# A change to a kernel

A Trainium2 kernel in raw Bass. Each change is traced through the code before it is run; then its result is given, and at the end why.

## The kernel

This version passes the check below. Parts that the changes do not touch are left out, as marked.

~~~python
import itertools
from contextlib import ExitStack
import concourse.bass as bass
from concourse import mybir
ALU = mybir.AluOpType
ACT = mybir.ActivationFunctionType
AX = mybir.AxisListType
F32 = mybir.dt.float32
F32R = mybir.dt.float32r
BF16 = mybir.dt.bfloat16
U16 = mybir.dt.uint16
I32 = mybir.dt.int32
P = 128
B, L, D = 4, 512, 512
KT = D // P
QT = L // P
HD = 64
# ... lines 18 to 25 left out
INTER = 1376
IT = (INTER + P - 1) // P
LUT = 16
TW = 2 * KT * P + D
LUT_COLS = 2 * KT * INTER + IT * D
LUT_CHUNKS = 32
LC = LUT_COLS // LUT_CHUNKS
HID = 4 * D
HT = HID // P
Q_COLS = KT * 2 * HID + HT * D
# ... lines 36 to 40 left out
class Shared:
    def __init__(self, nc):
        self.nc = nc
        self.open = []
    def begin(self):
        self.open.append((ExitStack(), []))
    def semaphore(self, name):
        ctx, used = self.open[-1]
        used.append(ctx.enter_context(self.nc.semaphore(name)))
        return used[-1]
    def clear_old(self, sp):
        for sem in self.open[0][1]:
            sp.sem_clear(sem)
    def drop_old(self):
        self.open.pop(0)[0].close()
def stand(s, engine):
    engine.sem_inc(s.stood, 1)
# ... lines 58 to 77 left out
def first_attention(s, xT_hi, xT_lo):
    nc = s.nc
    with ExitStack() as ctx:
        sb = lambda name, shape, dt=F32: ctx.enter_context(nc.sbuf_tensor(name, shape, dt))
        sem = lambda name: s.semaphore(name)
        raw = sb("b_raw", [P, KT * GW])
        wq = [sb(f"b_wq_{n}", [P, KT, GW], F32R) for n in ("hi", "lo")]
        wo = [sb(f"b_wo_{n}", [P, NPAIR, D], F32R) for n in ("hi", "lo")]
# ... lines 86 to 98 left out
        pT = [sb(f"b_pT_{n}", [P, 2, L], F32R) for n in ("hi", "lo")]
        o32 = sb("b_o32", [P, L])
        o = [sb(f"b_o_{n}", [P, NPAIR, L], F32R) for n in ("hi", "lo")]
# ... lines 102 to 157 left out
        t_ready = sem("b_t_ready")
        t_hi = sem("b_t_hi")
        t_lo = sem("b_t_lo")
# ... lines 161 to 185 left out
        def _(sp):
# ... lines 187 to 190 left out
            def stack_queries(block_index, pair):
                lo, hi = slice(0, HD), slice(HD, P)
# ... lines 193 to 195 left out
            def stack_keys(block_index, par):
                lo, hi = slice(0, HD), slice(HD, P)
# ... lines 198 to 244 left out
            lo, hi = slice(0, HD), slice(HD, P)
# ... lines 246 to 259 left out
        def _(pe):
# ... lines 261 to 361 left out
            def scores(g, b, st, before):
# ... lines 363 to 376 left out
                for bank, t in zip(banks, tiles):
                    lo = max(0, t - 1) * P
# ... lines 379 to 446 left out
        def _(pool):
# ... lines 448 to 490 left out
            def weight_rest(count, part, whi, wlo):
                pool.wait_ge(raw_hi, count)
                nc.gpsimd.tensor_tensor(wlo, part, whi.bitcast(F32), ALU.subtract).then_inc(raw_lo, 1)
# ... lines 494 to 557 left out
        def _(act):
            def rope_evacuate(r, v_read):
# ... lines 560 to 564 left out
                nc.scalar.copy(rope_x[:], s.M[:]).then_inc(rope_in, 1)
# ... lines 566 to 593 left out
            def exponentials(g, b, st, before):
# ... lines 595 to 597 left out
                if c == 0 and (before or h >= 2):
                    act.wait_ge(t_ready, 4 * (GQ * u + h) - 4)
# ... lines 600 to 613 left out
            def weight_split(count, part, whi):
                act.wait_ge(raw_in, 16 * count)
                nc.scalar.copy(whi, part).then_inc(raw_hi, 1)
            def unit(g, b, before, this):
                u = B * g + b
                full, half = slice(0, P), slice(0, HD)
                for st in range(STEPS):
# ... lines 621 to 628 left out
                    if this if st >= 3 else before:
                        j = STEPS * u + st - 3
                        for i in range(2):
                            act.wait_ge(t_ready, 2 * j + 1 + i)
                            nc.scalar.copy(pT[0][:, i, :], s.T[:, i, :]).then_inc(t_hi, 1)
# ... lines 634 to 663 left out
            def turned_high(b, tiles=range(KT)):
                for kt in tiles:
                    n = KT * b + kt
                    act.wait_ge(xt_ready, n + 1)
                    nc.scalar.copy(xT_hi[:, kt, L * b:L * (b + 1)], turn_banks[n % nturn]).then_inc(xt_hi, 1)
# ... lines 669 to 673 left out
            nc.scalar.copy(ident_bf[:], s.ident[:]).then_inc(window_cast, 1)
# ... lines 675 to 693 left out
        def _(dve):
# ... lines 695 to 728 left out
            def normalise(pair):
                dve.wait_ge(rb_m, pair + 1)
                dve.wait_ge(o_add, 2 * pair + 2)
                nc.vector.tensor_tensor(o32[:], o32[:], s.M[:], ALU.mult).then_inc(o_norm, 1)
# ... lines 733 to 740 left out
            def v_split(v_index, par):
# ... lines 742 to 745 left out
                nc.vector.tensor_tensor(v[:, par, :, HD:P], mv, v[:, par, :, 0:HD].bitcast(F32),
                                        ALU.subtract).then_inc(v_done, 1)
            def unit(g, b, before, this):
                u = B * g + b
                full, half = slice(0, P), slice(0, HD)
                for st in range(STEPS):
# ... lines 752 to 755 left out
                    if this if st >= 3 else before:
                        for i in range(2):
                            dve.wait_ge(t_hi, 2 * (STEPS * u + st - 3) + 1 + i)
                            nc.vector.tensor_tensor(pT[1][:, i, :], s.T[:, i, :], pT[0][:, i, :].bitcast(F32),
                                                    ALU.subtract).then_inc(t_lo, 1)
# ... lines 761 to 809 left out
            def turned_low(b, tiles=range(KT)):
                for kt in tiles:
                    n = KT * b + kt
                    cols = slice(L * b, L * (b + 1))
                    dve.wait_ge(xt_hi, n + 1)
                    nc.vector.tensor_tensor(xT_lo[:, kt, cols], turn_banks[n % nturn], xT_hi[:, kt, cols].bitcast(F32),
                                            ALU.subtract).then_inc(xt_lo, 1)
# ... lines 817 to 831 left out
            nc.vector.tensor_tensor(first_l, first_x, first_h.bitcast(F32), ALU.subtract).then_inc(first_lo, 1)
            for b in range(2, B):
                turned_low(b)
            pairs = lut[:].rearrange("p (j two) -> p j two", two=2)
            nc.vector.tensor_tensor(lut_step[:], pairs[:, :, 1], pairs[:, :, 0], ALU.subtract).then_inc(lut_diff, 1)
# ... lines 837 to 839 left out
            for g in range(1, NKV):
                for b in range(B):
# ... lines 842 to 852 stand in the diff
        self.dev = sb("dev", [P, QT])
        self.rstd = sb("rstd", [P, QT])
        self.stats_done = sem("stats_done")
        self.mv_done = sem("mv_done")
        self.var_done = sem("var_done")
# ... lines 858 to 864 stand in the diff
def norm_stats(s, n, x_of, b, dve, half=None):
    nc = s.nc
    tiles = range(QT) if half is None else range(QT // 2 * half, QT // 2 * (half + 1))
    for t in tiles:
        nc.vector.bn_stats(n.stats[:, t, :], x_of(t)).then_inc(n.stats_done, 1)
    for t in tiles:
        dve.wait_ge(n.stats_done, QT * b + t + 1)
        stand(s, dve)
        nc.vector.bn_aggr(n.mv[:, t, :], n.stats[:, t, :]).then_inc(n.mv_done, 1)
    if half != 0:
        dve.wait_ge(n.mv_done, QT * b + QT)
        nc.vector.tensor_scalar(n.var[:], n.mv[:, :, 1], EPS, None, ALU.add).then_inc(n.var_done, 1)
def norm_apply(s, n, x_of, xn, b, dve, half=None):
    nc = s.nc
    if half != 1:
        dve.wait_ge(n.dev_done, b + 1)
        nc.vector.reciprocal(n.rstd[:], n.dev[:]).then_inc(n.rstd_done, 1)
        dve.wait_ge(n.rstd_done, b + 1)
    for t in range(QT) if half is None else range(QT // 2 * half, QT // 2 * (half + 1)):
        nc.vector.tensor_scalar(xn[:, t, :], x_of(t), n.mv[:, t, 0:1], n.rstd[:, t:t + 1],
                                ALU.subtract, ALU.mult).then_inc(n.xn_done, 1)
def norm_vector(s, n, x_of, xn, b, dve):
    norm_stats(s, n, x_of, b, dve)
# ... lines 888 to 905 stand in the diff
def transpose_tensor(s, n, xn, b, pe, tiles=range(KT)):
    nc = s.nc
    pe.wait_ge(n.xn_done, QT * b + QT)
    for kt in tiles:
        if kt >= 2:
            pe.wait_ge(n.t_lo, KT * b + kt - 1)
        for t in range(QT):
            last = nc.tensor.transpose(s.T[:, kt % 2, P * t:P * (t + 1)], xn[:, t, P * kt:P * (kt + 1)], s.ident[:])
        last.then_inc(n.t_ready, 1)
def transpose_scalar(s, n, xT, b, act):
    for kt in range(KT):
        act.wait_ge(n.t_ready, KT * b + kt + 1)
        s.nc.scalar.copy(xT[0][:, kt, :], s.T[:, kt % 2, :]).then_inc(n.t_hi, 1)
def transpose_vector(s, n, xT, b, dve, tiles=range(KT)):
    for kt in tiles:
        dve.wait_ge(n.t_hi, KT * b + kt + 1)
        s.nc.vector.tensor_tensor(xT[1][:, kt, :], s.T[:, kt % 2, :], xT[0][:, kt, :].bitcast(F32),
                                  ALU.subtract).then_inc(n.t_lo, 1)
# ... lines 924 to 929 left out
def pieces_of(b, it):
    n = IT * b + it
    return list(range(PIECES_FROM[n], PIECES_FROM[n + 1])) if 0 <= n < len(PIECES_PER) else []
WQ_PIECES = 8
WQ_COLS = KT * D // WQ_PIECES
def first_ffn(s, whi, wlo, wq_sum):
    nc = s.nc
    w32 = s.w32_d.rearrange("p c n -> p (c n)")
# ... lines 938 to 946 stand in the diff
# ... lines 947 to 952 left out
        w_hi = sem("d_w_hi")
        w_lo = sem("d_w_lo")
# ... lines 955 to 972 left out
# ... lines 973 to 980 stand in the diff
            return slice(TW * it, min(TW * (it + 1), LUT_COLS))
        @block.sync
        def _(sp):
            def load(it):
                sp.dma_start(wlo[:, weights_of(it)].bitcast(F32), w32[:, weights_of(it)]).then_inc(w_in[it % AHEAD], 16)
# ... lines 986 to 1000 left out
            for q in range(Q_PIECES):
                for it in range(IT - AHEAD):
                    if pieces_of(0, it)[0] == q:
                        sp.wait_ge(w_hi, it + 1)
                        load(it + AHEAD)
                if q == pieces_of(1, 0)[0]:
                    sp.dma_start(wq_sum[:], s.w_q_d[0].rearrange("p k n -> p (k n)")).then_inc(wq_in, 16)
# ... lines 1008 to 1017 left out
            for i in range(2):
# ... lines 1019 to 1025 stand in the diff
                    return mm3(nc, out, [(whi[:, c:c + w], wlo[:, c:c + w]) for c in cols],
                               [(xT[0][:, kt, :], xT[1][:, kt, :]) for kt in range(KT)])
                def finish(it):
                    k, c = width(it), TW * it + 2 * KT * width(it)
                    pe.wait_ge(h_lo, IT * b + it + 1)
                    for t in range(QT):
                        tok = slice(P * t, P * (t + 1))
                        last = mm3(nc, s.S[:, t, :], [(h[0][0:k, it % 2, tok], h[1][0:k, it % 2, tok])],
                                   [(whi[0:k, c:c + D], wlo[0:k, c:c + D])], it == 0, it == IT - 1)
                    last.then_inc(down_done, 1)
                def sums(pieces):
                    for q in pieces:
                        if q > 0:
                            pe.wait_ge(q_scaled, q)
                        pe.wait_ge(q_cast, q + 1)
                        nc.tensor.matmul(s.M[:, 0:QP], blocks[:], q_abs[:, q % Q_SLOTS, :],
                                         start=True, stop=True).then_inc(q_sum, 1)
                pe.wait_ge(n.t_lo, KT * b + KT)
                for it in range(IT):
                    w = width(it)
                    pieces = pieces_of(b, it - 1)
                    if b == 0:
                        pe.wait_ge(w_lo, it + 1)
                    project(s.T[0:w, it % 2, :], 0, it).then_inc(gate_ready, 1)
                    sums(pieces[0:1])
                    pe.wait_ge(h_done, IT * b + it)
                    project(s.O[0:w, :], 1, it).then_inc(up_ready, 1)
# ... lines 1053 to 1073 stand in the diff
                cols = weights_of(it)
                pool.wait_ge(w_hi, it + 1)
                nc.gpsimd.tensor_tensor(wlo[:, cols], wlo[:, cols].bitcast(F32), whi[:, cols].bitcast(F32),
                                        ALU.subtract).then_inc(w_lo, 1)
            weight_rest(0)
            weight_rest(1)
            for it in range(2, IT):
                weight_rest(it)
            pool.wait_ge(wq_in, 16)
            for i in range(WQ_PIECES * (GQ - 1)):
# ... lines 1084 to 1087 left out
                nc.gpsimd.tensor_tensor(wq_sum[:, cols], wq_sum[:, cols], wq_part[:], ALU.add).then_inc(wq_added, 1)
        @block.scalar
        def _(act):
            def weight_split(it):
                cols = weights_of(it)
                act.wait_ge(w_in[it % AHEAD], 16 * (it // AHEAD + 1))
# ... lines 1094 to 1100 stand in the diff
                    if IT * b + it > 0:
                        act.wait_ge(h_lo, IT * b + it)
# ... lines 1103 to 1109 stand in the diff
                        if q >= Q_SLOTS:
                            act.wait_ge(q_done, q - Q_SLOTS + 1)
                        nc.scalar.copy(q_w[:, q % Q_SLOTS, :], q_raw[:, q % 4, :])
# ... lines 1113 to 1131 stand in the diff
                                            ALU.mult, ALU.max).then_inc(q_scaled, 1)
                def quantise(q):
# ... lines 1134 to 1143 left out
                    nc.vector.tensor_tensor(t, t, a, ALU.subtract).then_inc(q_step, 1)
# ... lines 1145 to 1149 left out
                for it in range(IT):
# ... lines 1151 to 1155 left out
                    dve.wait_ge(silu_done, IT * b + it + 1)
                    dve.wait_ge(up_ready, IT * b + it + 1)
                    nc.vector.tensor_tensor(silu[0:w, :], silu[0:w, :], s.O[0:w, :], ALU.mult).then_inc(h_done, 1)
                    for q in pieces[1:2]:
                        scale(q)
# ... lines 1161 to 1186 stand in the diff
E_SLOTS = 6
# ... lines 1188 to 1190 left out
def e_projection(n):
# ... lines 1192 to 1194 left out
    g = E_PAIRS * (n // E_STEPS) + j
# ... lines 1196 to 1202 stand in the diff
    at = E_TURNED.get(st)
    return (b + 1, at[1]) if at and at[0] == place else None
def e_out(n):
    b, st = divmod(n, E_STEPS)
# ... lines 1207 to 1210 left out
def second_attention(s, w, pool_of_rows):
    nc = s.nc
# ... lines 1213 to 1220 stand in the diff
        hi = sb("e_hi", [P, L], F32R)
        lo = sb("e_lo", [P, L], F32R)
# ... lines 1223 to 1227 left out
        pT = [sb(f"e_pT_{m}", [P, 2, L], F32R) for m in ("hi", "lo")]
        o = [sb(f"e_o_{m}", [P, E_SLOTS, L], F32R) for m in ("hi", "lo")]
# ... lines 1230 to 1238 left out
        w_hi = sem("e_w_hi")
        w_lo = [sem(f"e_w_lo_{x}") for x in "qkvo"]
# ... lines 1241 to 1258 left out
        t_ready = sem("e_t_ready")
        t_hi = sem("e_t_hi")
        t_lo = sem("e_t_lo")
# ... lines 1262 to 1273 left out
        def _(sp):
# ... lines 1275 to 1284 left out
            sp.wait_ge(w_lo[1], 1)
            sp.dma_start(probs[:, 0], s.w_o_d).then_inc(w_in[2], 16)
            s.clear_old(sp)
            for g in range(B * E_PAIRS):
# ... lines 1289 to 1292 left out
                for head, rows in enumerate((LOW, HIGH)):
                    for to in (LOW, HIGH):
                        dst += [kh[to, g % 2, head, :], kl[to, g % 2, head, :]]
                        srcs += [hi[rows, :], lo[rows, :]]
# ... lines 1297 to 1299 left out
        def _(pe):
            freed = []
            def project(name, g, first, last, bank):
                b, j = divmod(g, E_PAIRS)
# ... lines 1304 to 1310 stand in the diff
                for p in range(first, last):
                    ins = nc.tensor.matmul(bank, *products[p], start=p == 0, stop=p == len(products) - 1)
                if last == len(products):
                    if name == "v":
                        ins.then_inc(vT_ready, 1)
                        freed.append((vT_in, g + 1))
                    else:
# ... lines 1318 to 1330 stand in the diff
                for t in range(QT):
                    last = nc.tensor.transpose(s.M[:, P * t:P * (t + 1)], vT[:, P * t:P * (t + 1)], s.ident[:])
                last.then_inc(v_m, 1)
                freed.append((v_done, g + 1))
            def turn_spread(g):
                pe.wait_ge(*freed.pop())
# ... lines 1337 to 1342 left out
            def project_out(b, t, bank):
                tok = slice(P * t, P * (t + 1))
                if b == 0:
                    pe.wait_ge(w_lo[3], 1)
# ... lines 1347 to 1369 left out
            def transposes(m):
# ... lines 1371 to 1373 left out
                for i in range(2):
                    kt = 2 * c + i
                    if m > 0:
                        pe.wait_ge(t_lo, 2 * m - 1 + i)
# ... lines 1378 to 1380 left out
                    last.then_inc(t_ready, 1)
            def values(m):
# ... lines 1383 to 1388 left out
                for i in range(2):
                    pe.wait_ge(t_lo, 2 * m + 1 + i)
# ... lines 1391 to 1395 left out
            def step(n):
# ... lines 1397 to 1408 left out
                if e_out(n):
                    b, t = e_out(n)
                    pe.wait_ge(*freed.pop())
                    project_out(b, t, s.M[:])
                    freed.append((x_added, QT * b + t + 1))
# ... lines 1414 to 1417 left out
                if e_pair(n, 0, 7) is not None:
# ... lines 1419 to 1432 stand in the diff
                project(name, 0, 0, 12, bank)
            pe.wait_ge(m_in, 1)
            turn_v(0)
            for n in range(E_ALL + 4):
                step(n)
# ... lines 1438 to 1440 left out
        def _(pool):
            def qk_rest(r):
                pool.wait_ge(qk_hi, r + 1)
                nc.gpsimd.tensor_tensor(lo[:], m32, hi[:].bitcast(F32), ALU.subtract).then_inc(qk_lo, 1)
# ... lines 1445 to 1450 left out
            def o_rest(g):
# ... lines 1452 to 1460 stand in the diff
                if e_pair(n, 0, 6) is not None:
# ... lines 1462 to 1468 left out
        def _(act):
            def evacuate(name, g, bank):
# ... lines 1471 to 1482 left out
                if r > 0:
# ... lines 1484 to 1490 stand in the diff
                nc.scalar.activation(nm[:, m % 2, :], mx[:, m % 2, :], ACT.Copy, scale=-SCALE).then_inc(nm_ready, 1)
            def exponentials(m):
                head, c = divmod(m, 2)
                g = head // 2
                if c == 0 and head >= 2:
                    act.wait_ge(t_ready, 4 * head - 4)
                if m % 4 == 0 and g >= 2:
                    act.wait_ge(rden_done, g - 1)
                if c == 0 and head < 2:
                    act.wait_ge(w_lo[2 if head else 3], 1)
# ... lines 1501 to 1520 left out
            def weight_split(i):
# ... lines 1522 to 1530 stand in the diff
                evacuate(name, 0, bank)
            weight_split(3)
            for n in range(E_ALL + 5):
# ... lines 1534 to 1538 left out
                if 0 <= n - 3 < E_ALL:
                    for i in range(2):
                        act.wait_ge(t_ready, 2 * (n - 3) + 1 + i)
                        nc.scalar.copy(pT[0][:, i, :], s.T[:, i, :]).then_inc(t_hi, 1)
                if e_turned(n, "a"):
                    turned_high(*e_turned(n, "a"), s.M[:])
# ... lines 1545 to 1548 left out
                if e_projection(n):
# ... lines 1550 to 1564 stand in the diff
                mv = s.M[:].rearrange("p (t h d) -> p t h d", t=QT, h=2)
# ... lines 1566 to 1570 left out
                nc.vector.tensor_tensor(v[:, g % 2, :, :, HD:P], mv, v[:, g % 2, :, :, 0:HD].bitcast(F32),
                                        ALU.subtract).then_inc(v_done, 1)
# ... lines 1573 to 1590 left out
            def normalise(g):
# ... lines 1592 to 1594 left out
                nc.vector.tensor_tensor(of, of, s.M[:], ALU.mult).then_inc(o_norm, 1)
            def add_output(b, t, bank):
                xt = s.x[:, QT * b + t, :]
# ... lines 1598 to 1620 stand in the diff
            weight_rest(3)
            dve.wait_ge(consts, 5)
            for n in range(E_ALL + 4):
# ... lines 1624 to 1626 left out
                if 0 <= n - 3 < E_ALL:
                    for i in range(2):
                        dve.wait_ge(t_hi, 2 * (n - 3) + 1 + i)
                        nc.vector.tensor_tensor(pT[1][:, i, :], s.T[:, i, :], pT[0][:, i, :].bitcast(F32),
                                                ALU.subtract).then_inc(t_lo, 1)
# ... lines 1632 to 1637 left out
                if e_out(n):
                    add_output(*e_out(n), s.M[:])
                if e_pair(n, 1, -2) is not None:
                    v_split(e_pair(n, 1, -2))
                if e_pair(n, 0, 7) is not None:
# ... lines 1643 to 1649 stand in the diff
TC = 2 * KT * P + D
def last_ffn(s, w):
    nc = s.nc
# ... lines 1653 to 1663 stand in the diff
        square = sb("f_square", [P, L])
# ... lines 1665 to 1688 left out
        block = ctx.enter_context(nc.Block())
        @block.sync
        def _(sp):
            for it in range(HT):
# ... lines 1693 to 1695 left out
                    sp.wait_ge(widened, it - 1)
# ... lines 1697 to 1703 stand in the diff
        @block.tensor
        def _(pe):
            def batch(b, after):
                def project(out, col):
                    for kt in range(KT):
                        lhs = w[:, col + P * kt:col + P * (kt + 1)]
                        nc.tensor.matmul(out, lhs, xT[0][:, kt, :], start=kt == 0, stop=False)
                        last = nc.tensor.matmul(out, lhs, xT[1][:, kt, :], start=False, stop=kt == KT - 1)
                    return last
                def finish(it):
                    pe.wait_ge(h_lo, HT * b + it + 1)
                    rhs = w[:, TC * (it + 1) - D:TC * (it + 1)]
                    for t in range(QT):
                        tok = slice(P * t, P * (t + 1))
                        nc.tensor.matmul(s.S[:, t, :], h[0][:, it % 2, tok], rhs, start=it == 0, stop=False)
# ... lines 1719 to 1725 stand in the diff
                    project(s.T[:, it % 2, :], TC * it).then_inc(gate_ready, 1)
                    pe.wait_ge(h_done, HT * b + it)
                    project(s.O[:], TC * it + KT * P).then_inc(up_ready, 1)
                    if it == 1:
# ... lines 1730 to 1740 stand in the diff
                    last = nc.tensor.matmul(s.M[:, 2 * t:2 * t + 2], squares[:, P * t:P * (t + 1)], ones[:],
# ... lines 1742 to 1755 stand in the diff
                    pool.wait_ge(squares_done, HT * b + it)
                    out = squares if it == 0 else square
                    ins = nc.gpsimd.tensor_tensor(out[:], h32[:, it % 2, :], h32[:, it % 2, :], ALU.mult)
                    ins.then_inc(squared, 1)
                    pool.wait_ge(squared, HT * b + it + 1)
                    if it == 0:
# ... lines 1762 to 1773 stand in the diff
                act.wait_ge(raw_in[it % 2], 16 * (it // 2 + 1))
                nc.scalar.copy(w[:, TC * it:TC * (it + 1)], raw[:, it % 2, :]).then_inc(widened, 1)
            def batch(b, before, after):
                for it in range(HT):
                    if not before and it + 2 < HT:
                        widen(it + 2)
                    act.wait_ge(gate_ready, HT * b + it + 1)
                    nc.scalar.activation(silu[:], s.T[:, it % 2, :], ACT.Silu).then_inc(silu_done, 1)
                    act.wait_ge(h_done, HT * b + it + 1)
# ... lines 1783 to 1801 stand in the diff
        @block.vector
        def _(dve):
            nc.vector.memset(ones[:], 1.0).then_inc(ones_done, 1)
            def batch(b, before, after):
                for it in range(HT):
                    dve.wait_ge(silu_done, HT * b + it + 1)
                    dve.wait_ge(up_ready, HT * b + it + 1)
                    if it >= 2:
                        dve.wait_ge(squares_done, HT * b + it - 1)
                    nc.vector.tensor_tensor(h32[:, it % 2, :], silu[:], s.O[:], ALU.mult).then_inc(h_done, 1)
                    dve.wait_ge(h_hi, HT * b + it + 1)
# ... lines 1813 to 1840 stand in the diff
def build(nc, a, out):
    with ExitStack() as ctx:
# ... lines 1843 to 1847 left out
        s.cos_d, s.sin_d, s.ident_d, s.window_d = a["cos"], a["sin"], a["ident"], a["window"]
# ... lines 1849 to 1851 left out
        s.stood = ctx.enter_context(nc.semaphore("stood"))
        s.S = ctx.enter_context(nc.psum_tensor("S", [P, QT, L], F32))
        s.T = ctx.enter_context(nc.psum_tensor("T", [P, 2, L], F32))
        s.O = ctx.enter_context(nc.psum_tensor("O", [P, L], F32))
        s.M = ctx.enter_context(nc.psum_tensor("M", [P, L], F32))
        s.x = ctx.enter_context(nc.sbuf_tensor("x", [P, B * QT, D], F32))
        s.ident = ctx.enter_context(nc.sbuf_tensor("ident", [P, P], F32))
        with ExitStack() as c:
            xT_hi = c.enter_context(nc.sbuf_tensor("xT_hi", [P, KT, B * L], F32R))
            xT_lo = c.enter_context(nc.sbuf_tensor("xT_lo", [P, KT, B * L], F32R))
# ... lines 1862 to 1881 stand in the diff
    turn = np.concatenate([np.arange(0, 16), np.arange(32, 48), np.arange(16, 32), np.arange(48, 64)])
    heads = i["L0_attn_W_qkv"].reshape(D, (GQ + 2) * NKV, HD)
# ... lines 1884 to 1896 left out
    for it in range(IT):
# ... lines 1898 to 1939 left out
~~~

## The check

Each version is built for the chip and then run in the instruction-level simulator with its race detector on. The run must end, and the outputs must be finite and agree with the reference within bounds. A version can fail by a data race, a semaphore race, a deadlock, NaN or inf, wrong values, a read of memory that it has not written, or a refusal by the build. The simulator fills memory that was never written with NaN and refuses most reads of bytes that still belong to an earlier tile. The race detector takes semaphore waits and drains, with what follows from them, as order. Queue order serves between TensorE's matmuls and transposes, except in the row-tile case below; on another engine it does not order a compute instruction's write after an earlier compute instruction's read, whatever the distance. It also counts as data races, when nothing orders them, two engines on one PSUM bank and 32-partition quadrant, reads included; two matmuls from different row tiles of one tiling mode into one bank and quadrant; and two Pool instructions in which different Q7 cores both read or both write the same 16 partitions, the cores being counted from each operand's start partition. A wait on an engine's compute instruction covers its earlier compute instructions. Most reads of SBUF or PSUM bytes last written under another tensor's name are refused, padding included.

## Change 1, to the kernel above

~~~diff
--- before.py
+++ after.py
@@ -842,11 +842,9 @@
                     unit(g, b, True, True)
             unit(NKV, 0, True, False)
 class Norm:
-    def __init__(self, nc, ctx, name, keeps=True, semaphore=None):
-        self.keeps = keeps
+    def __init__(self, nc, ctx, name):
         sb = lambda n, shape, dt=F32: ctx.enter_context(nc.sbuf_tensor(f"{name}n_{n}", shape, dt))
-        semaphore = semaphore or (lambda n: ctx.enter_context(nc.semaphore(n)))
-        sem = lambda n: semaphore(f"{name}n_{n}")
+        sem = lambda n: ctx.enter_context(nc.semaphore(f"{name}n_{n}"))
         self.stats = sb("stats", [P, QT, 6])
         self.mv = sb("mv", [P, QT, 2])
         self.var = sb("var", [P, QT])
@@ -858,7 +856,6 @@
         self.dev_done = sem("dev_done")
         self.rstd_done = sem("rstd_done")
         self.xn_done = sem("xn_done")
-        self.kept = sem("kept")
         self.t_ready = sem("t_ready")
         self.t_hi = sem("t_hi")
         self.t_lo = sem("t_lo")
@@ -888,18 +885,13 @@
     norm_apply(s, n, x_of, xn, b, dve)
 NORM_IT = 3
 def norm_between(s, n, xn, b, dve, step, x_of=None):
-    x_of = x_of or (lambda t: s.x[:, QT * b + t, :])
+    x_of = x_of or (lambda t: s.x[:, QT * (b % B) + t, :])
     if step in (0, 1):
         norm_stats(s, n, x_of, b, dve, step)
     if step in (3, 4):
-        if step == 3 and n.keeps:
-            dve.wait_ge(n.kept, QT * b)
         norm_apply(s, n, x_of, xn, b, dve, step - 3)
-def norm_keep(s, n, xn, b, pool):
-    for t in range(QT):
-        pool.wait_ge(n.xn_done, QT * b + t + 1)
-        stand(s, pool)
-        s.nc.gpsimd.tensor_copy(s.x[:, QT * b + t, :], xn[:, t, :]).then_inc(n.kept, 1)
+def rows_of(s, b):
+    return s.x[:, QT * (b % B):QT * (b % B + 1), :]
 def norm_scalar(s, n, b, act):
     act.wait_ge(n.var_done, b + 1)
     s.nc.scalar.activation(n.dev[:], n.var[:], ACT.Sqrt).then_inc(n.dev_done, 1)
@@ -938,9 +930,8 @@
     with ExitStack() as ctx:
         sb = lambda name, shape, dt=F32: ctx.enter_context(nc.sbuf_tensor(name, shape, dt))
         sem = lambda name: s.semaphore(name)
-        n = Norm(nc, ctx, "d", keeps=False, semaphore=sem)
+        n, xT = s.norm, s.xT
         wq_part = sb("d_wq_part", [P, WQ_COLS])
-        xT = [sb(f"d_xT_{m}", [P, KT, L], F32R) for m in ("hi", "lo")]
         silu = sb("d_silu", [P, L])
         h = [sb(f"d_h_{m}", [P, 2, L], F32R) for m in ("hi", "lo")]
         q_raw = sb("d_q_raw", [P, 4, QP])
@@ -973,8 +964,6 @@
         wq_part_in = sem("d_wq_part_in")
         wq_added = sem("d_wq_added")
         block = ctx.enter_context(nc.Block())
-        def rows_of(b):
-            return s.x[:, QT * b:QT * (b + 1), :]
         def width(it):
             return min(P, INTER - P * it)
         def weights_of(it):
@@ -1019,7 +1008,7 @@
                 sp.wait_ge(q_out[i], 16 * (Q_PIECES // 2))
         @block.tensor
         def _(pe):
-            def batch(b, after):
+            def batch(b):
                 def project(out, base, it):
                     w = width(it)
                     cols = [TW * it + (base * KT + kt) * w for kt in range(KT)]
@@ -1053,21 +1042,18 @@
                     sums(pieces[1:2])
                     if it == 1:
                         pe.wait_ge(x_added, QT * b)
-                    if after and it == IT - 1:
+                    if it == IT - 1:
                         pe.wait_ge(silu_done, IT * b + IT)
-                        transpose_tensor(s, n, rows_of(b + 1), b + 1, pe, (0, 1))
+                        transpose_tensor(s, n, rows_of(s, b + 1), b + 1, pe, (0, 1))
                     if it >= 1:
                         finish(it - 1)
                     sums(pieces[2:])
-                if after:
-                    transpose_tensor(s, n, rows_of(b + 1), b + 1, pe, (2, 3))
+                transpose_tensor(s, n, rows_of(s, b + 1), b + 1, pe, (2, 3))
                 finish(IT - 1)
             pe.wait_ge(blocks_cast, 1)
-            transpose_tensor(s, n, rows_of(0), 0, pe)
-            batch(0, True)
-            for b in range(1, B - 1):
-                batch(b, True)
-            batch(B - 1, False)
+            transpose_tensor(s, n, rows_of(s, 0), 0, pe)
+            for b in range(B):
+                batch(b)
         @block.gpsimd
         def _(pool):
             def weight_rest(it):
@@ -1094,7 +1080,7 @@
                 nc.scalar.copy(whi[:, cols], wlo[:, cols].bitcast(F32)).then_inc(w_hi, 1)
             act.wait_ge(blocks_in, 16)
             nc.scalar.copy(blocks[:], q_raw[:, 0, 0:P]).then_inc(blocks_cast, 1)
-            def batch(b, after):
+            def batch(b):
                 for it in range(IT):
                     w = width(it)
                     act.wait_ge(gate_ready, IT * b + it + 1)
@@ -1103,7 +1089,7 @@
                     nc.scalar.activation(silu[0:w, :], s.T[0:w, it % 2, :], ACT.Silu).then_inc(silu_done, 1)
                     act.wait_ge(h_done, IT * b + it + 1)
                     nc.scalar.copy(h[0][0:w, it % 2, :], silu[0:w, :]).then_inc(h_hi, 1)
-                    if after and it == IT - 1:
+                    if it == IT - 1:
                         transpose_scalar(s, n, xT, b + 1, act)
                     for q in pieces_of(b, it):
                         act.wait_ge(q_in[q % 4], 16 * (q // 4 + 1))
@@ -1113,19 +1099,17 @@
                         nc.scalar.activation(q_abs[:, q % Q_SLOTS, :], q_raw[:, q % 4, :], ACT.Abs).then_inc(q_cast, 1)
                     if b == 0 and it + 2 < IT:
                         weight_split(it + 2)
-                    if after and it == NORM_IT + 1:
+                    if it == NORM_IT + 1:
                         norm_scalar(s, n, b + 1, act)
             weight_split(0)
             weight_split(1)
             norm_scalar(s, n, 0, act)
             transpose_scalar(s, n, xT, 0, act)
-            batch(0, True)
-            for b in range(1, B - 1):
-                batch(b, True)
-            batch(B - 1, False)
+            for b in range(B):
+                batch(b)
         @block.vector
         def _(dve):
-            def batch(b, after):
+            def batch(b):
                 def scale(q):
                     dve.wait_ge(q_sum, q + 1)
                     nc.vector.tensor_scalar(q_scale[:], s.M[:, 0:QP], 1.0 / GROUP, QUANT_MIN,
@@ -1161,26 +1145,23 @@
                     dve.wait_ge(h_hi, IT * b + it + 1)
                     nc.vector.tensor_tensor(h[1][0:w, it % 2, :], silu[0:w, :], h[0][0:w, it % 2, :].bitcast(F32),
                                             ALU.subtract).then_inc(h_lo, 1)
-                    if after and it == IT - 1:
+                    if it == IT - 1:
                         transpose_vector(s, n, xT, b + 1, dve, (0, 1))
                     for q in pieces[1:2]:
                         quantise(q)
                     for q in pieces[2:]:
                         scale(q)
                         quantise(q)
-                    if after:
-                        norm_between(s, n, rows_of(b + 1), b + 1, dve, it - NORM_IT)
-                if after:
-                    transpose_vector(s, n, xT, b + 1, dve, (2, 3))
+                    norm_between(s, n, rows_of(s, b + 1), b + 1, dve, it - NORM_IT)
+                transpose_vector(s, n, xT, b + 1, dve, (2, 3))
                 dve.wait_ge(down_done, IT * b + IT)
                 for t in range(QT):
                     xt = s.x[:, QT * b + t, :]
                     nc.vector.tensor_tensor(xt, xt, s.S[:, t, :], ALU.add).then_inc(x_added, 1)
-            norm_vector(s, n, lambda t: s.x[:, t, :], rows_of(0), 0, dve)
+            norm_vector(s, n, lambda t: s.x[:, t, :], rows_of(s, 0), 0, dve)
             transpose_vector(s, n, xT, 0, dve)
-            for b in range(B - 1):
-                batch(b, True)
-            batch(B - 1, False)
+            for b in range(B):
+                batch(b)
 E_STEPS = 2 * NKV
 E_ALL = B * E_STEPS
 E_PAIRS = NKV // 2
@@ -1196,7 +1177,7 @@
     return (name, g) if g < B * E_PAIRS else None
 def e_turned(n, place):
     b, st = divmod(n, E_STEPS)
-    if b + 1 >= B:
+    if b >= B:
         return None
     if st == 9 and place == "c":
         return b + 1, 2
@@ -1213,8 +1194,7 @@
     with ExitStack() as ctx:
         sb = lambda name, shape, dt=F32: ctx.enter_context(nc.sbuf_tensor(name, shape, dt))
         sem = lambda name: s.semaphore(name)
-        n_ = Norm(nc, ctx, "e", keeps=False, semaphore=sem)
-        xT = [sb(f"e_xT_{m}", [P, KT, L], F32R) for m in ("hi", "lo")]
+        n_, xT = s.norm, s.xT
         wq_sum = pool_of_rows
         vT, m32 = wq_sum[:, 0:L], wq_sum[:, L:2 * L]
         o32 = wq_sum[:, 2 * L:4 * L].rearrange("p (two n) -> p two n", two=2)
@@ -1304,7 +1284,7 @@
                 i = "qkv".index(name)
                 cols = slice(P * j, P * (j + 1))
                 if first == 0:
-                    pe.wait_ge(n_.t_lo, KT * (b + 1))
+                    pe.wait_ge(n_.t_lo, KT * (B + b + 1))
                     if freed:
                         pe.wait_ge(*freed.pop())
                 products = [(w[a][:, i, kt, cols], xT[x][:, kt, :]) for kt in range(KT) for a, x in ((0, 0), (0, 1), (1, 0))]
@@ -1318,13 +1298,13 @@
                         ins.then_inc(m_ready, 1)
                         freed.append((m_in, 2 * g + "qk".index(name) + 1))
             def turn_x(b, kt):
-                pe.wait_ge(n_.xn_done, QT * (b + 1))
+                pe.wait_ge(n_.xn_done, QT * (B + b + 1))
                 pe.wait_ge(*freed.pop())
                 for t in range(QT):
-                    last = nc.tensor.transpose(s.M[:, P * t:P * (t + 1)], s.x[:, QT * b + t, P * kt:P * (kt + 1)],
+                    last = nc.tensor.transpose(s.M[:, P * t:P * (t + 1)], rows_of(s, b)[:, t, P * kt:P * (kt + 1)],
                                                s.ident[:])
                 last.then_inc(n_.t_ready, 1)
-                freed.append((n_.t_lo, KT * b + kt + 1))
+                freed.append((n_.t_lo, KT * (B + b) + kt + 1))
             def turn_v(g):
                 pe.wait_ge(*freed.pop())
                 pe.wait_ge(vT_in, g + 1)
@@ -1419,14 +1399,6 @@
                     turn_spread(e_pair(n, 0, 7))
                 if e_turned(n, "c"):
                     turn_x(*e_turned(n, "c"))
-            pe.wait_ge(n_.xn_done, QT)
-            for kt in range(KT):
-                if kt >= 2:
-                    pe.wait_ge(n_.t_lo, kt - 1)
-                for t in range(QT):
-                    last = nc.tensor.transpose(s.T[:, kt % 2, P * t:P * (t + 1)], s.x[:, t, P * kt:P * (kt + 1)],
-                                               s.ident[:])
-                last.then_inc(n_.t_ready, 1)
             for name, bank in (("q", s.M[:]), ("k", s.O[:]), ("v", s.S[:, 3, :])):
                 freed.clear()
                 pe.wait_ge(w_lo["qkv".index(name)], 1)
@@ -1452,9 +1424,6 @@
                 pool.wait_ge(o_hi, g + 1)
                 nc.gpsimd.tensor_tensor(o[1][:, g % E_SLOTS, :], o32[:, g % 2, :],
                                         o[0][:, g % E_SLOTS, :].bitcast(F32), ALU.subtract).then_inc(o_lo, 1)
-            pool.wait_ge(w_hi, 1)
-            nc.gpsimd.tensor_tensor(w[1][:, 0].rearrange("p k n -> p (k n)"), wq_sum[:],
-                                    w[0][:, 0].rearrange("p k n -> p (k n)").bitcast(F32), ALU.subtract).then_inc(w_lo[0], 1)
             qk_rest(0)
             qk_rest(1)
             for n in range(E_ALL + 5):
@@ -1484,7 +1453,7 @@
                     act.wait_ge(stacked, 192 * (r // 2) + 64 * (r % 2))
                 nc.scalar.copy(hi[:], m32).then_inc(qk_hi, 1)
             def turned_high(b, kt, bank):
-                act.wait_ge(n_.t_ready, KT * b + kt + 1)
+                act.wait_ge(n_.t_ready, KT * (B + b) + kt + 1)
                 nc.scalar.copy(xT[0][:, kt, :], bank).then_inc(n_.t_hi, 1)
             def negated_maximum(m):
                 act.wait_ge(mx_done, m + 1)
@@ -1522,9 +1491,6 @@
                 act.wait_ge(w_in[i - 1], 16)
                 nc.scalar.copy(w[0][:, i], probs[:, (i - 1) % 2]).then_inc(w_hi, 1)
             nc.scalar.copy(w[0][:, 0].rearrange("p k n -> p (k n)"), wq_sum[:]).then_inc(w_hi, 1)
-            norm_scalar(s, n_, 0, act)
-            for kt in range(KT):
-                turned_high(0, kt, s.T[:, kt % 2, :])
             weight_split(1)
             weight_split(2)
             for name, bank in (("q", s.M[:]), ("k", s.O[:]), ("v", s.S[:, 3, :])):
@@ -1550,15 +1516,15 @@
                     evacuate(*e_projection(n), s.M[:])
                 if e_turned(n, "c"):
                     turned_high(*e_turned(n, "c"), s.M[:])
-                if st == 2 and b + 1 < B:
-                    norm_scalar(s, n_, b + 1, act)
+                if st == 2 and b < B:
+                    norm_scalar(s, n_, B + b + 1, act)
         @block.vector
         def _(dve):
             flat = s.S[:].rearrange("p t n -> p (t n)")
             diagonal = [flat[:, 0:1280].rearrange("p (i n) -> p i n", i=2)[:, :, 0:P],
                         flat[:, 768:2048].rearrange("p (i n) -> p i n", i=2)[:, :, 512:640]]
             def turned_low(b, kt, bank):
-                dve.wait_ge(n_.t_hi, KT * b + kt + 1)
+                dve.wait_ge(n_.t_hi, KT * (B + b) + kt + 1)
                 nc.vector.tensor_tensor(xT[1][:, kt, :], bank, xT[0][:, kt, :].bitcast(F32),
                                         ALU.subtract).then_inc(n_.t_lo, 1)
             def v_split(g):
@@ -1598,23 +1564,23 @@
                 dve.wait_ge(out_m, QT * b + t + 1)
                 nc.vector.tensor_tensor(xt, xt, bank, ALU.add).then_inc(x_added, 1)
             def norm(b, st):
-                x_of = lambda t: s.x[:, QT * b + t, :]
+                x_of = lambda t: rows_of(s, b)[:, t, :]
                 if st in (0, 1):
-                    norm_stats(s, n_, x_of, b, dve, st)
+                    norm_stats(s, n_, x_of, B + b, dve, st)
                 if st in (4, 5):
-                    norm_apply(s, n_, x_of, s.x[:, QT * b:QT * (b + 1), :], b, dve, st - 4)
+                    norm_apply(s, n_, x_of, rows_of(s, b), B + b, dve, st - 4)
             def weight_rest(i):
                 dve.wait_ge(w_hi, i + 1)
                 nc.vector.tensor_tensor(w[1][:, i], probs[:, (i - 1) % 2], w[0][:, i].bitcast(F32),
                                         ALU.subtract).then_inc(w_lo[i], 1)
-            norm_vector(s, n_, lambda t: s.x[:, t, :], s.x[:, 0:QT, :], 0, dve)
+            dve.wait_ge(w_hi, 1)
+            nc.vector.tensor_tensor(w[1][:, 0].rearrange("p k n -> p (k n)"), wq_sum[:],
+                                    w[0][:, 0].rearrange("p k n -> p (k n)").bitcast(F32), ALU.subtract).then_inc(w_lo[0], 1)
             nc.vector.memset(ignore[:], IGNORE).then_inc(consts, 1)
             for t in range(QT - 1):
                 nc.vector.memset(s.S[:, t, P * (t + 1):L], IGNORE).then_inc(consts, 1)
             dve.wait_ge(causal_in, 16)
             nc.vector.tensor_copy(causal[:], spread[:].rearrange("p t h d -> p (t h d)")[:, 0:P].bitcast(I32)).then_inc(consts, 1)
-            for kt in range(KT):
-                turned_low(0, kt, s.T[:, kt % 2, :])
             weight_rest(1)
             weight_rest(2)
             v_split(0)
@@ -1643,7 +1609,7 @@
                     normalise(e_pair(n, 0, 7))
                 if e_turned(n, "c"):
                     turned_low(*e_turned(n, "c"), s.M[:])
-                if b + 1 < B:
+                if b < B:
                     norm(b + 1, st)
             for t in range(QT):
                 add_output(B - 1, t, s.S[:, t, :])
@@ -1653,11 +1619,9 @@
     with ExitStack() as ctx:
         sb = lambda name, shape, dt=F32: ctx.enter_context(nc.sbuf_tensor(name, shape, dt))
         sem = lambda name: ctx.enter_context(nc.semaphore(name))
-        n = Norm(nc, ctx, "f")
-        n2 = Norm(nc, ctx, "f2", keeps=False)
-        xn = sb("f_xn", [P, QT, D])
+        n, xT = s.norm, s.xT
+        n2 = Norm(nc, ctx, "f2")
         y = sb("f_y", [P, QT, D])
-        xT = [sb(f"f_xT_{m}", [P, KT, L], F32R) for m in ("hi", "lo")]
         silu = sb("f_silu", [P, L])
         h32 = sb("f_h32", [P, 2, L])
         h = [sb(f"f_h_{m}", [P, 2, L], F32R) for m in ("hi", "lo")]
@@ -1697,7 +1661,7 @@
                 per = TC // QP
                 sp.dma_start(raw[:, it % 2, :].rearrange("p (q n) -> p q n", q=per),
                              s.wq_d[per * it:per * (it + 1)].rearrange("q p n -> p q n")).then_inc(raw_in[it % 2], 16)
-            with sp.Fori(0, B) as b:
+            for b in range(B):
                 sp.wait_ge(n2.xn_done, QT * b + QT)
                 sp.dma_start(s.out_d[b].rearrange("(t p) d -> p t d", p=P), y[:]).then_inc(stored, 16)
             sp.wait_ge(stored, 16 * B)
@@ -1719,7 +1683,7 @@
                         last = nc.tensor.matmul(s.S[:, t, :], h[1][:, it % 2, tok], rhs, start=False,
                                                 stop=it == HT - 1)
                     last.then_inc(down_done, 1)
-                pe.wait_ge(n.t_lo, KT * b + KT)
+                pe.wait_ge(n.t_lo, KT * (2 * B + b + 1))
                 for it in range(HT):
                     if isinstance(b, int) and b == 0:
                         pe.wait_ge(widened, it + 1)
@@ -1730,11 +1694,11 @@
                         pe.wait_ge(x_added, QT * b)
                     if after and it == HT - 1:
                         pe.wait_ge(silu_done, HT * b + HT)
-                        transpose_tensor(s, n, xn, b + 1, pe, (0, 1))
+                        transpose_tensor(s, n, rows_of(s, b + 1), 2 * B + b + 1, pe, (0, 1))
                     if it >= 1:
                         finish(it - 1)
                 if after:
-                    transpose_tensor(s, n, xn, b + 1, pe, (2, 3))
+                    transpose_tensor(s, n, rows_of(s, b + 1), 2 * B + b + 1, pe, (2, 3))
                 finish(HT - 1)
                 pe.wait_ge(squares_done, HT * (b + 1))
                 for t in range(QT):
@@ -1742,14 +1706,13 @@
                                             start=True, stop=True)
                 last.then_inc(sums_ready, 1)
             pe.wait_ge(ones_done, 1)
-            transpose_tensor(s, n, xn, 0, pe)
             batch(0, True)
-            with pe.Fori(1, B - 1) as b:
+            for b in range(1, B - 1):
                 batch(b, True)
             batch(B - 1, False)
         @block.gpsimd
         def _(pool):
-            def batch(b, after):
+            def batch(b):
                 pool.wait_ge(sums_ready, b)
                 for it in range(HT):
                     pool.wait_ge(h_done, HT * b + it + 1)
@@ -1762,12 +1725,8 @@
                         pool.sem_inc(squares_done, 1)
                     else:
                         nc.gpsimd.tensor_tensor(squares[:], squares[:], square[:], ALU.add).then_inc(squares_done, 1)
-                    if after and it == NORM_IT + 4:
-                        norm_keep(s, n, xn, b + 1, pool)
-            norm_keep(s, n, xn, 0, pool)
-            with pool.Fori(0, B - 1) as b:
-                batch(b, True)
-            batch(B - 1, False)
+            for b in range(B):
+                batch(b)
         @block.scalar
         def _(act):
             def widen(it):
@@ -1783,19 +1742,17 @@
                     nc.scalar.copy(h[0][:, it % 2, :], h32[:, it % 2, :]).then_inc(h_hi, 1)
                     if it == NORM_IT + 1:
                         if after:
-                            norm_scalar(s, n, b + 1, act)
+                            norm_scalar(s, n, 2 * B + b + 1, act)
                         if before:
                             norm_scalar(s, n2, b - 1, act)
                 if after:
-                    transpose_scalar(s, n, xT, b + 1, act)
+                    transpose_scalar(s, n, xT, 2 * B + b + 1, act)
                 act.wait_ge(ms_done, b + 1)
                 nc.scalar.activation(rms[:], ms[:], ACT.Sqrt).then_inc(rms_done, 1)
             widen(0)
             widen(1)
-            norm_scalar(s, n, 0, act)
-            transpose_scalar(s, n, xT, 0, act)
             batch(0, False, True)
-            with act.Fori(1, B - 1) as b:
+            for b in range(1, B - 1):
                 batch(b, True, True)
             batch(B - 1, True, False)
             norm_scalar(s, n2, B - 1, act)
@@ -1813,28 +1770,25 @@
                     nc.vector.tensor_tensor(h[1][:, it % 2, :], h32[:, it % 2, :], h[0][:, it % 2, :].bitcast(F32),
                                             ALU.subtract).then_inc(h_lo, 1)
                     if after:
-                        norm_between(s, n, xn, b + 1, dve, it - NORM_IT)
+                        norm_between(s, n, rows_of(s, b + 1), 2 * B + b + 1, dve, it - NORM_IT)
                     if before:
                         norm_between(s, n2, y, b - 1, dve, it - NORM_IT, lambda t: y[:, t, :])
                 if after:
-                    transpose_vector(s, n, xT, b + 1, dve)
+                    transpose_vector(s, n, xT, 2 * B + b + 1, dve)
                 dve.wait_ge(sums_ready, b + 1)
                 nc.vector.tensor_scalar(ms[:], s.M[:, 0:2 * QT].rearrange("p (t o) -> p t o", o=2)[:, :, 0],
                                         1.0 / HID, RMS_EPS, ALU.mult, ALU.add).then_inc(ms_done, 1)
                 dve.wait_ge(rms_done, b + 1)
                 nc.vector.reciprocal(rrms[:], rms[:]).then_inc(rrms_done, 1)
                 dve.wait_ge(rrms_done, b + 1)
-                dve.wait_ge(n.kept, QT * b + QT)
                 dve.wait_ge(stored, 16 * b)
                 stand(s, dve)
                 for t in range(QT):
                     nc.vector.scalar_tensor_tensor(y[:, t, :], s.S[:, t, :], rrms[:, t:t + 1], s.x[:, QT * b + t, :],
                                                    ALU.mult, ALU.add).then_inc(x_added, 1)
                 dve.wait_ge(x_added, QT * b + QT)
-            norm_vector(s, n, lambda t: s.x[:, t, :], xn, 0, dve)
-            transpose_vector(s, n, xT, 0, dve)
             batch(0, False, True)
-            with dve.Fori(1, B - 1) as b:
+            for b in range(1, B - 1):
                 batch(b, True, True)
             batch(B - 1, True, False)
             norm_vector(s, n2, lambda t: y[:, t, :], y, B - 1, dve)
@@ -1862,20 +1816,23 @@
             s.begin()
             first_attention(s, xT_hi, xT_lo)
         with ExitStack() as kept:
-            wq_sum = kept.enter_context(nc.sbuf_tensor("wq_sum", [P, KT * D], F32))
+            s.norm = Norm(nc, kept, "x")
+            s.xT = [kept.enter_context(nc.sbuf_tensor(f"xT_one_{m}", [P, KT, L], F32R)) for m in ("hi", "lo")]
+            with ExitStack() as inner:
+                wq_sum = inner.enter_context(nc.sbuf_tensor("wq_sum", [P, KT * D], F32))
+                with ExitStack() as c:
+                    whi, wlo = (c.enter_context(nc.sbuf_tensor(f"ffn_{n}", [P, LUT_COLS], F32R)) for n in ("hi", "lo"))
+                    s.begin()
+                    first_ffn(s, whi, wlo, wq_sum)
+                    s.drop_old()
+                with ExitStack() as c:
+                    w = [c.enter_context(nc.sbuf_tensor(f"w2_{n}", [P, 4, KT, D], F32R)) for n in ("hi", "lo")]
+                    s.begin()
+                    second_attention(s, w, wq_sum)
+                    s.drop_old()
             with ExitStack() as c:
-                whi, wlo = (c.enter_context(nc.sbuf_tensor(f"ffn_{n}", [P, LUT_COLS], F32R)) for n in ("hi", "lo"))
-                s.begin()
-                first_ffn(s, whi, wlo, wq_sum)
-                s.drop_old()
-            with ExitStack() as c:
-                w = [c.enter_context(nc.sbuf_tensor(f"w2_{n}", [P, 4, KT, D], F32R)) for n in ("hi", "lo")]
-                s.begin()
-                second_attention(s, w, wq_sum)
-                s.drop_old()
-        with ExitStack() as c:
-            w = c.enter_context(nc.sbuf_tensor("ternary", [P, Q_COLS], F32R))
-            last_ffn(s, w)
+                w = c.enter_context(nc.sbuf_tensor("ternary", [P, Q_COLS], F32R))
+                last_ffn(s, w)
 def _lay_out(i):
     import numpy as np
     f32 = np.float32
~~~

### Trace

1. Hunks in order.
- `Norm`: loses `keeps`, `semaphore` and `kept`; nine semaphores remain.
- `norm_between`: row index becomes `b % B`. `norm_keep` goes, and a global `rows_of(s, b)` appears.
- `first_ffn`: uses `s.norm` and `s.xT`; `after` goes, so batch 3 also normalises and turns index 4.
- `e_turned`: the limit becomes `b >= B`.
- `second_attention`: shared norm, indices shifted by B; the initial norm and turn go; the `w_lo[0]` subtraction moves from Pool to DVE.
- `last_ffn`: shared norm shifted by 2B; `f_xn`, `norm_keep`, the initial norm/turn and the `kept` wait go; Fori loops become Python loops.
- `build`: norm and `xT_one_*` live in `kept`, `wq_sum` in `inner`.

2. Counts on the shared norm. `first_ffn` runs index 0, then b+1 for b=0..3, so 0..4. `second_attention` calls `norm(b + 1, st)` for b=0..3 with `B + b`: indices 5..8. `last_ffn` uses `2 * B + b + 1` for b=0..2: 9..11. The chain has no gap. `t_lo` is 20 after the first phase, and `project` waits `KT * (B + b + 1)` = 20 at b=0. After the second phase it is 36, and `pe.wait_ge(n.t_lo, KT * (2 * B + b + 1))` asks 36. `xn_done` for `turn_x(4, kt)` is 4*9 = 36, the total after index 8. The counts agree.

3. Does `clear_old` wipe a norm count? It clears only semaphores taken through `s.semaphore`. `Norm` now takes `nc.semaphore` from `kept`, so they survive the clears. The number of live semaphores falls.

4. `first_ffn`, b=3, IT=11. Steps 0 and 1 at it=3,4 read rows 0..3 of `s.x`. DVE wrote them at the end of batch 0 with `x_added`. PE waits `x_added` >= 12 at it==1 of batch 3, and DVE at it=2 waits `up_ready`, which a later PE instruction raises. The read is ordered. `norm_scalar` comes at it=4 and the apply at it=6,7. The end of the batch adds only to rows 12..15, so normalised rows 0..3 are left alone.

5. Turning index 4 at it=10. `s.T` slots 0 and 1 are free after `silu_done` >= 44. Slots for kt 2,3 wait `t_lo` 17 and 18, raised by DVE's `(0, 1)` turn. ACT copies `xT[0]` after `t_ready`, issued by PE after both projections of it=10. Could this hang against the quantisation pieces? PE needs any casts of `pieces_of(3, 9)`, which ACT would issue in its it=9, before its turn. Any casts of ACT's own at it=10 come after the turn, and PE's turn does not wait for them. No cycle shows.

6. In `second_attention`, does moving the `w_lo[0]` work lose an order? DVE waits `w_hi` >= 1 and reads `wq_sum` and `w[0][:, 0]`. Aliases of `wq_sum` (`vT`, `m32`, `o32`) are written by evacuation after a PE projection, and PE first waits `w_lo[0]`. DVE takes F32R output and F32 inputs from SBUF, all starting at partition 0, one flat 2048 run: legal.

7. The removed turns also carried waits. Previously `t_lo` from DVE after the `memset(s.S...)` lines told PE the mask was in place. Now `t_lo` 20 is already met. PE still waits `w_lo[1]` and `w_lo[2]` before k and v, and DVE's `weight_rest(1)` comes after the memsets and the causal copy. Scores are issued after those projections, so the cover remains. The same `w_lo[1]` wait on SP stays after them too.

8. Are the block boundaries enough for memory reuse? The old code has ACT copy into `w[0][:, 0]`, over `ffn_*` memory, as early work, although ACT's last waits in `first_ffn` do not include `down_done` of PE's last reads. The boundary must order the engines. DVE's write of `w[1][:, 0]` and its memsets over banks it read in `x_added` rest on that same boundary. DVE had also waited `down_done` 44 before its adds, so PE's last reads of `ffn_*` precede them independently.

9. Second phase, b=3 (n from `3 * E_STEPS`). `norm(4, 0)` and `norm(4, 1)` read rows 0..3, last added by `add_output(0, t)`; the `x_added` entry in `freed` is waited by PE before its next use of M, and DVE later waits on PE. Normalisation in place touches no row 12..15. `turn_x(4, kt)` pops one `freed` entry and appends `t_lo` `KT * 8 + kt + 1`, that is 33..36, which ACT's `t_ready` and DVE's `t_hi` waits at the same index match. The pop/append balance holds although `e_projection` returns None for g >= 16. For n >= `E_ALL`, b is 4, so `e_turned`, `norm` and `norm_scalar` all stop together.

10. Does turning index 8 overwrite `xT` while batch 3 is still projected? Batch 3's pairs are placed as batch 2's are, before that batch's turns. PE executes its queue in order and ACT's copy waits PE's later `t_ready`. The deciding constants of `E_TURNED` are left out, but the placement repeats for every b.

11. `last_ffn`. At b=0, `xT` was written as `xT_one_*` and is read under that name. Rows 0..3 hold normalised x, which the residual `scalar_tensor_tensor` needs; `norm_keep` used to put the same values there. For b=1, rows 4..7 are written in place by DVE at it=6,7 of batch 0. PE waits `xn_done` 40 before turning, then DVE waits `t_hi`, so the residual read is ordered after the apply. Without `kept`, Pool no longer touches `s.x`. `bn_stats` and the in-place write are separated by `stats_done`, `mv_done` and `dev_done`.

12. Python loops: `batch(0..3)` cover the same b. `isinstance(b, int) and b == 0` stays false for b=1,2, and `widen` depends on `before`. SP stores b=0..3 against `n2.xn_done`, and `n2` keeps indices 0..3. Pool's batch 0 waits `sums_ready` >= 0 as before.

13. Space: in the first two phases the same tensors exist once each; in the last, `f_xn` (8 KiB) disappears. Names `xn_*` and `xT_one_*` are new and unique among those printed.

14. Weighing: no fault was found. The riskiest new access is the normalisation of rows 0..3 in the last batch of a phase, closed by PE's `x_added` wait followed by DVE's `up_ready` wait (and `freed` in attention). The mask order is still covered by `pe.wait_ge(w_lo["qkv".index(name)], 1)`. The forecast is a pass, with left-out schedule constants as the remaining doubt.

Verdict before the run: it passes the check (chance of passing: 86 in 100).

### Result

The version passed the check. It also gave the right result on a Trainium2 chip.

## Why change 1 passed

A near version deadlocked:

~~~text
DeadlockException: Deadlock detected!
simulate(): machine quiescent with 15 timeline(s) still parked — deadlock:
  Core 0: ACT waits for DVE, DVE waits for ACT.
  Core 0: ACT is stuck at I-29820 (Activation, kernel.py:897): xn_var_done (Sem162) is 8 and must be >= 9. DVE I-33531 (TensorScalarPtr, kernel.py:873) would add 1, but comes 135 instructions after I-30756, where DVE is stuck; 2 mor
~~~

From that version to this one:

~~~diff
--- before.py
+++ after.py
@@ -1610,5 +1610,5 @@
                 if e_turned(n, "c"):
                     turned_low(*e_turned(n, "c"), s.M[:])
-                if b + 1 < B:
+                if b < B:
                     norm(b + 1, st)
             for t in range(QT):
~~~

The shared norm keeps one running count across three phases, so DVE must raise every count that ACT waits for, and must be able to do so without ACT first passing that wait. The near version breaks this in the last attention batch. Its ACT line is `if st == 2 and b < B: norm_scalar(s, n_, B + b + 1, act)`, which at b=3 waits `var_done` >= 9. In the passing version DVE meets it because its guard is also `if b < B:`, so `norm(4, st)` runs with index 8.

The near version differs only in DVE's guard, `if b + 1 < B:`. `first_ffn` then raises `var_done` five times (indices 0 to 4) and attention three times (5 to 7), which makes 8. The message says exactly this: `xn_var_done (Sem162) is 8 and must be >= 9` at ACT's I-29820. DVE's next increment, I-33531, is likely the one for the next index in `last_ffn`. It comes 135 instructions after I-30756, where DVE is stuck. The message gives the cycle as ACT waits for DVE and DVE waits for ACT, but the printed part does not name the semaphore at I-30756.

The deciding rule, that a counted wait needs its increment issued before the producer blocks on the waiter, comes from the code and the message. The passing version also gave the right result on the chip.

The trace in hindsight. The forecast was right. Steps 2 and 9 decided it: step 2 lists attention's indices as 5 to 8, and step 9 states that `e_turned`, `norm` and `norm_scalar` "all stop together", which is what the near version lacked.

Step 10 rests on left-out constants of `E_TURNED`. Step 9's bound of 16 rests on `E_PAIRS = NKV // 2`, where the line that sets `NKV` is not printed, and its balance of `freed` on partly left-out lines. Step 8 assumes that the block boundary orders the engines. The simulator's pass shows that none of these points made the version fail the check; it does not by itself confirm the number 16. The chip gave the right result in the run made, which is not proof against every timing.

To carry over. When per-phase semaphores are merged into one running count, compare the guard and index range of each producer with those of every waiter, above all in the last batch of a phase that used to be skipped.
